# Residual stack of RNN, state-space and LSTM layers over four sequences

A Trainium2 kernel in raw Bass, and a series of changes to it. Each change is traced through the code, then its result is given.

The kernel walks 1024 tokens of four sequences in 32 chunks of `CT` = 32 steps. It is software-pipelined: in chunk i the RNN runs chunk i, the state-space layer chunk i - 1, the LSTM chunk i - 2 and the output layer chunk i - 3. In every RNN or LSTM step after the layer's first, the tensor engine multiplies the split state in `hrs` or `hls` by resident weights into PSUM. The Vector engine transposes and sums the partial products, ScalarE applies the activations, and Pool copies the next step's inputs into `tr` and `tr_r`. Two alternating semaphore sets order these engines; SP clears the previous chunk's set once four engines have raised `arrive`, then releases each engine through `go`.

## The inputs

The reference program's inputs, by name, type and shape:

~~~text
x: float32 [4, 1024, 512]
cond_1024: float32 [4, 512]
L0_cond_Wx: float32 [512, 512]
L0_cond_Wh: float32 [512, 512]
L0_cond_b: float32 [512]
L1_cond_conv_b: float32 [512]
L1_cond_Wp: float32 [512, 128]
L1_cond_bp: float32 [128]
L1_cond_Ws: float32 [512, 64]
L1_cond_bs: float32 [64]
L1_cond_A_log: float32 [64]
L1_cond_dt_log: float32 [64]
L1_cond_Wo: float32 [64, 512]
L1_cond_bo: float32 [512]
L2_cond_Wx: float32 [512, 2048]
L2_cond_Wh: float32 [512, 2048]
L2_cond_b: float32 [2048]
L3_cond_base_layer: float32 [512, 512]
L3_cond_w1: float32 [512, 512]
L3_cond_b1: float32 [512]
L3_cond_w2: float32 [512, 8192]
L3_cond_b2: float32 [8192]
L3_cond_ln_g: float32 [512]
L3_cond_ln_b: float32 [512]
~~~

## The kernel

This version passes the check below. Parts that the changes do not touch are left out, as marked.

~~~python
import numpy as np
import concourse.bass as bass
from concourse import mybir
from contextlib import ExitStack
F32 = mybir.dt.float32
F16 = mybir.dt.float16
U32 = mybir.dt.uint32
ALU = mybir.AluOpType
ACT = mybir.ActivationFunctionType
AX = mybir.AxisListType
RMAX = bass.bass_isa.ReduceOp.max
P = 128
NB, T, D = 4, 1024, 512
CT = 32
NCH = T // CT
TOK = NB * CT
KB = D // P
QC = 32
NQ = P // QC
G = 4
GB = G * KB
NS = 64
TAPS = 4
RANK = 8
LN_EPS = 1e-5
H_SCALE = 4096.0
R_SCALE = 8192.0
NH = 2
HB = KB // NH
HG = G * HB
HW = HG * QC
RW = KB * QC
LO = 16
XS = 2 * LO
PIECES = [(a, a + 4) for a in range(0, CT, 4)]
# ... lines 36 to 38 left out
WQ = W2C // NQ
DP = WQ // RANK
W2BUFS = 3
VROWS = 56
XT_STEP = 4
HALO_STEP = 14
OUT_STEPS = [11, 28, 29, 30]
OUT_FREE_STEP = 8
SSM_MMS = [("u", TAPS - 1, b) for b in range(KB)] + [(c, k, b) for c in "BC" for k in range(TAPS) for b in range(KB)]
SSM_CUTS = [0, 8, 16, 24, 32, 32, 36]
EXP_STEP = 2
SERIES_STEP = 3
CT_STEP = 6
L0_STEPS = [6, 7, 8, 10]
X1_STEP = 6
WO_STEP = 9
X2_STEP = 10
HOLD_STEPS = [31]
HS = CT * NB // 2
HT = HS // 2
LOG1P = (1.9999999998028126, 0.66666679307440023, 0.39998690902876916, 0.28620722106320493, 0.21393250697162652, 0.24413067815745709)
ARRIVE_STEP = 20
L2_STEP = 12
W1_STEP = 1
GELU_STEP = 2
W2_STEPS = [5 + -(-5 * q // 4) for q in range(W2N)]
LMAX_STEP = 5
LMAX_W = 1024
LMAX_N = KB * G * D // LMAX_W
LSCALE_STEP = LMAX_STEP + LMAX_N
LSPLIT_STEP = LSCALE_STEP + 3
H0_STEPS = [LSPLIT_STEP + G * (k + 1) for k in range(KB)]
WPK_STEP = 3
CB_STEP = 9
SSM_PREP_STEP = CT - 1
LAYER_STEP = CT
FIRST_HOLD = 6
def chunk_work(i):
    return dict(rnn=0 <= i < NCH, l0=i >= 0 and i + 1 < NCH, l0_after=i >= 0 and i + 2 < NCH, mid=1 <= i <= NCH,
                lstm=2 <= i <= NCH + 1, out=3 <= i <= NCH + 2)
FIRST_FULL, LAST_FULL = 4, NCH - 3
assert (LAST_FULL + 1 - FIRST_FULL) % 2 == 0
HEAD = list(range(0, FIRST_FULL))
TAIL = list(range(LAST_FULL + 1, NCH + 3))
def resid_stack_kernel(nc, x, cond, l0_Wx, l0_Wh, l0_b, conv_b, Wp, bp, Ws, bs, A_log, dt_log, Wo, bo,
                       l2_Wx, l2_Wh, l2_b, base, w1, b1, w2, b2, ln_g, ln_b, out):
    ctx = ExitStack()
    with ctx:
        def sb(name, shape, dt=F32):
            return ctx.enter_context(nc.sbuf_tensor(name, shape, dt))
        def pb(name):
            return ctx.enter_context(nc.psum_tensor(name, [P, 512], F32))
        def sem(name):
            return ctx.enter_context(nc.semaphore(name))
        stage = sb("stage", [P, 3 * 2048])
        def reuse(at):
            return stage[:, at * KB * TOK:(at + 1) * KB * TOK]
        whl = sb("lstm_Wh_parts", [P, KB, NH, 2, NQ, HW], F16)
# ... lines 97 to 129 left out
        def hidden(v):
            return v.rearrange("p (b t n) -> p b t n", b=KB, t=CT)
        HALO = TAPS - 1
# ... lines 133 to 149 left out
        prod = [sb(f"lstm_ig_fc{h}", [P, 2, HB * NB]) for h in range(NH)]
        o_s = [sb(f"lstm_o_scaled{h}", [P, HB * NB]) for h in range(NH)]
        tc = [sb(f"lstm_tanh_c{h}", [P, HB * NB]) for h in range(NH)]
        zabs, zmax, ez, den, rden, sr, qr, bt, ct, drive, pol_a, pol_b, st_ = [
            stage[:, 3 * 512 + HS * q:3 * 512 + HS * (q + 1)] for q in range(13)]
        wpk = stage[:, 6 * 512:10 * 512].rearrange("p (k b c) -> p k b c", k=TAPS, b=KB)
        y = stage[:, 11 * 512:11 * 512 + HS]
        states = st_.rearrange("p (t n) -> p t n", n=2)
        wo_pad = sb("ssm_Wo_by_half", [P, 2, D])
        st0 = sb("state0", [P, 2])
        spw = sb("softplus_work", [P, 9, 2])
        whl32 = wxl
        xl_flat = [t[:, :, :, :].rearrange("p t g n -> p (t g n)") for t in xl]
        w1s = xl_flat[1].rearrange("p (k n) -> p k n", k=KB)
        w2s = [layer[:, q, :, :].rearrange("p k d -> p (k d)") for q in range(W2BUFS)]
# ... lines 165 to 174 left out
        psL0, psL1, psR, psOut, psX, psS, psA, psB = [pb(n) for n in
            ("ps_lstm0", "ps_lstm1", "ps_rnn", "ps_out", "ps_x", "ps_ssm", "ps_lstm_in_a", "ps_lstm_in_b")]
        psL = (psL0, psL1)
        arg_r = psR[:, RW:RW + KB * NB].rearrange("p (g n) -> p g n", n=NB)
        arg = [psL0[:, HW + h * HG * NB:HW + (h + 1) * HG * NB].rearrange("p (g n) -> p g n", n=NB) for h in range(NH)]
        psI = (psA, psB)
        d_rnnw, d_rnnx, d_x0, d_rows, d_crow, d_lstmw, d_w1, d_wx, d_ssm, d_xab, d_base, d_b2 = [sem(n) for n in
            ("d_rnnw", "d_rnnx", "d_x0", "d_rows", "d_crow", "d_lstmw", "d_w1", "d_wx", "d_ssm", "d_xab", "d_base", "d_b2")]
        d_w2 = [sem(f"d_w2_{q}") for q in range(W2BUFS)]
        q_id, q_vec, q_cleared = [sem(n) for n in ("q_id", "vec_chain", "cleared")]
        (rows_mm, x0_mm, x0_t, xr0_mm, rmax, rmax_all, r_scaled, r_hi, r_split, rnn_h0_mm, ln_var, ln_std, ln_rows, ln_mm, ln_t,
         w1_mm, hm_t, hm_ready, w2_mm, xw_ready, lmax_s, lmax_all, l_scaled, l_src, l_hi, l_split, lstm_h0_mm, ab_exp,
         ssm_consts, layer_mm, layer_ready, wpk_ready, cb_mm, cb_ready, lmax_row, lmax_top) = [sem(n) for n in (
# ... lines 188 to 190 left out
            "layer_mm", "layer_ready", "wpk_ready", "cb_mm", "cb_ready", "lstm_max_row", "lstm_max_top")]
        arrive = sem("engines_arrived")
        x_arrived = sem("x_arrived")
        go = {e: sem(f"go_{e}") for e in ("pe", "act", "vec", "pool")}
        names = [f"{n}{h}" for h in range(NH) for n in ("lstm_mm", "lstm_summed", "lstm_gated", "lstm_cell", "lstm_tanhc",
                                                        "lstm_h_ready", "lstm_in_ready")]
        names += ["rnn_mm", "rnn_x_filled", "rnn_summed", "rnn_tanh", "rnn_h_hi", "rnn_h_ready", "vec_done", "pool_done", "act_done",
                  "xT_mm", "xT_ready", "l0_mm", "l0_ready", "b_mm", "c_mm", "exp_ready", "ct_ready", "y_ready", "wo_mm",
                  "x2_ready", "l2_mm", "l2_ready", "out_mm", "out_ready", "out_stored", "x1_ready", "x3_ready", "next_x_arrived"]
        sets = [{n: sem(f"{n}_{e}") for n in names} for e in range(2)]
        set_range = []
        for e in range(2):
            nums = sorted(s.num for s in sets[e].values())
            assert nums == list(range(nums[0], nums[0] + len(nums)))
            set_range.append(range(nums[0], nums[-1] + 1))
        block = ctx.enter_context(nc.Block())
        def rows(w):
            return w.rearrange("(k p) n -> p k n", p=P)
        def pipeline(eng, body):
            for i in HEAD:
                body(i, i % 2, i, chunk_work(i), chunk_work(i - 1))
            with nc.Fori(FIRST_FULL, LAST_FULL, 2, engines=[eng.engine], hint_back_edge=True, head_slot={eng.engine: 0}) as i:
                for h in range(2):
                    body(i + h, (FIRST_FULL + h) % 2, None, chunk_work(FIRST_FULL + h), chunk_work(FIRST_FULL + 1))
            for i in TAIL:
                body(i, i % 2, i, chunk_work(i), chunk_work(i - 1))
        def next_chunk(eng, name):
            eng.wait_ge(go[name], 1)
            eng.sem_clear(go[name])
        @block.sync
        def _(sp):
            x_v = x.rearrange("n (i t) d -> i n t d", t=CT)
            out_v = out.rearrange("n (i t) d -> i n t d", t=CT)
            def load_w2(q):
                g, k = q // KB, q % KB
                sp.dma_start(w2s[q % W2BUFS], w2[P * k:P * (k + 1), W2C * g:W2C * (g + 1)]).then_inc(d_w2[q % W2BUFS], 16)
            sp.dma_start(xrow[:, :], x_v[0]).then_inc(d_x0, 16)
            sp.dma_start(whr32, rows(l0_Wh)).then_inc(d_rnnw, 16)
            sp.dma_start(wxr[:, :, :], rows(l0_Wx)).then_inc(d_rnnx, 16)
            sp.wait_ge(d_rows, 16 * 12)
            sp.dma_start(w1s, rows(w1)).then_inc(d_w1, 16)
            sp.dma_start(wp[:, :, :], rows(Wp)).then_inc(d_ssm, 16)
            sp.dma_start(ws[:, :, :], rows(Ws)).then_inc(d_ssm, 16)
            sp.wait_ge(q_id, 3)
            for h in range(2):
                sp.dma_start(wo_pad[NS * h:NS * (h + 1), h, :], Wo[:, :]).then_inc(d_ssm, 16)
            sp.dma_start(whl32[:, :, :], rows(l2_Wh)).then_inc(d_lstmw, 16)
            for q in range(W2BUFS - 1):
                load_w2(q)
            def body(i, par, known, w, p):
                S, S_last = sets[par], sets[1 - par]
                if known == 1:
                    sp.wait_ge(l_split, NH * KB * G)
                    sp.wait_ge(lstm_h0_mm, KB)
                    sp.dma_start(wxl[:, :, :], rows(l2_Wx)).then_inc(d_wx, 16)
                if w["l0_after"]:
                    sp.wait_ge(S["xT_mm"], 1)
                    sp.dma_start(xrow[:, :], x_v[i + 2]).then_inc(S["next_x_arrived"], 16)
                if known == 0:
                    sp.wait_ge(r_split, KB)
                    sp.wait_ge(rnn_h0_mm, 1)
                    for q in range(W2BUFS - 1, W2N):
                        if q >= W2BUFS:
                            sp.wait_ge(w2_mm, q - W2BUFS + 1)
                        load_w2(q)
                    sp.dma_start(baseI, rows(base)).then_inc(d_base, 16)
                    sp.wait_ge(w1_mm, 1)
                    for e, dst in ((0, xab[:, :, :]), (1, xbb)):
                        sp.wait_ge(xw_ready, W2G // 2 * (e + 1))
                        for q in range(NQ):
                            for n in range(NB):
                                sp.dma_start(dst[:, n, :].rearrange("r (a q d) -> r a q d", q=NQ, d=DP)[:, :, q, :],
                                             xw[QC * q + n:QC * q + n + 1, e, :, :, :]).then_inc(d_xab, 16)
                if p["out"]:
                    sp.wait_ge(S_last["out_stored"], 16 * NB)
                sp.wait_ge(arrive, 4)
                sp.sem_clear(set_range[1 - par])
                sp.sem_clear(arrive)
                for e in go.values():
                    sp.sem_inc(e, 1)
                if w["out"]:
                    sp.wait_ge(S["out_ready"], 1)
                    for n in range(NB):
                        sp.dma_start(out_v[i - 3, n], orow[CT * n:CT * (n + 1), :]).then_inc(S["out_stored"], 16)
            pipeline(sp, body)
            sp.wait_ge(sets[TAIL[-1] % 2]["out_stored"], 16 * NB)
        @block.gpsimd
        def _(pool):
            nc.gpsimd.memset(ident[:, :], 0.0).then_inc(q_id, 1)
            pool.wait_ge(q_id, 1)
            nc.gpsimd.affine_select(out=ident[:, :], in_=ident[:, :], compare_op=ALU.not_equal, fill=1.0, base=0,
                                    pattern=[[-1, P]], channel_multiplier=1).then_inc(q_id, 1)
            pool.wait_ge(q_id, 2)
            nc.gpsimd.memset(wo_pad[:, :, :], 0.0).then_inc(q_id, 1)
            pool.wait_ge(q_id, 3)
            pool.wait_ge(rmax, 1)
            nc.gpsimd.partition_all_reduce(wmaxa[:, 0:1], wmax[:, 0:1], P, RMAX).then_inc(rmax_all, 1)
            def body(_i, par, known, w, p):
                S, S_last = sets[par], sets[1 - par]
                n = [0]
                def step(ins):
                    n[0] += 1
                    ins.then_inc(S["pool_done"], 1)
                    pool.wait_ge(S["pool_done"], n[0])
                Q = nc.gpsimd
                def fill(s):
                    for h in range(NH):
                        if s >= 2:
                            pool.wait_ge(S[f"lstm_summed{h}"], s - 1)
                        elif p["lstm"]:
                            pool.wait_ge(S_last[f"lstm_summed{h}"], CT - 1 + s)
                        Q.tensor_copy(tr[h][s % 2][:, :, XS:XS + NB],
                                      xl[par][:, s, h * HG:(h + 1) * HG, :]).then_inc(S[f"lstm_in_ready{h}"], 1)
                def fill_rnn(s):
                    if s >= 2:
                        pool.wait_ge(S["rnn_summed"], s - 1)
                    else:
                        if p["rnn"]:
                            pool.wait_ge(S_last["rnn_summed"], CT - 1 + s)
                        if s == 0 and p["l0"]:
                            pool.wait_ge(S_last["l0_ready"], KB)
                        if s == 0 and known == 0:
                            pool.wait_ge(x0_t, 1 + KB)
                    Q.tensor_copy(tr_r[s % 2][:, :, XS:XS + NB], xr[par][:, :, s, :]).then_inc(S["rnn_x_filled"], 1)
                def x1_piece(a, z, par=par, S=S):
                    pool.wait_ge(S["rnn_tanh"], z)
                    Q.tensor_tensor(x1T[par][:, :, HALO + a:HALO + z, :], xT[par][:, :, a:z, :], hr[:, :, a:z, :], ALU.add
                                    ).then_inc(S["x1_ready"], 1)
                def x3_piece(a, z, par=par, S=S):
                    for h in range(NH):
                        pool.wait_ge(S[f"lstm_h_ready{h}"], z)
                    Q.tensor_tensor(x3s[par][:, :, a:z, :], x2s[par][:, :, a:z, :], hl[:, :, a:z, :], ALU.add
                                    ).then_inc(S["x3_ready"], 1)
                if w["lstm"]:
                    pool.wait_ge(S_last["l2_ready"], GB)
                if w["rnn"]:
                    fill_rnn(0)
# ... lines 328 to 356 left out
        def _(act):
# ... lines 358 to 377 left out
            act.dma_start(xrow[:, :], x.rearrange("n (i t) d -> i n t d", t=CT)[1]).then_inc(x_arrived, 16)
            nc.scalar.activation(stat[:, 6:7], stat[:, 2:3], ACT.Tanh).then_inc(ln_std, 1)
            act.wait_ge(r_scaled, 1)
            for k in range(KB):
                nc.scalar.activation(whr[:, k, 0, :, :].rearrange("p j (b c) -> p j b c", b=KB),
                                     whr32[:, k, :].rearrange("p (b j c) -> p j b c", b=KB, c=QC),
                                     ACT.Identity, scale=wscale[:, 0:1]).then_inc(r_hi, 1)
            act.wait_ge(r_scaled, 2)
            for m in range(KB):
                act.wait_ge(xr0_mm, m // 2 + 1)
                nc.scalar.activation(xr[0][:, m, :, :], (psA, psB)[m // 2][:, TOK * m:TOK * (m + 1)].rearrange("p (t n) -> p t n", n=NB),
                                     ACT.Identity, bias=b_rsc[:, m:m + 1], scale=xscale_r[:, :]).then_inc(x0_t, 1)
            gate_scale = act.alloc_register("gate_scale")
            rnn_scale = act.alloc_register("rnn_scale")
            act.reg_load(rnn_scale, unscale[0:1, 0:1].bitcast(U32))
            A = nc.scalar
            def body(_i, par, known, w, p):
                S, S_last = sets[par], sets[1 - par]
                def hidden_layer():
                    act.wait_ge(hm_t, 1)
                    for m in range(KB):
                        A.activation(hmT[:, m, 0:NB], hm_arg[:, m, 0:NB], ACT.Gelu, bias=b1T[:, m:m + 1]).then_inc(hm_ready, 1)
                def low_rank_rows(g):
                    act.wait_ge(w2_mm, KB * (g + 1))
                    A.activation(xw[:, g // (W2G // 2), :, g % (W2G // 2), :],
                                 (psB, psOut)[g % 2][:, 0:WQ].rearrange("p (d r) -> p r d", r=RANK), ACT.Copy).then_inc(xw_ready, 1)
                def lstm_weights(u):
                    k, g = u // G, u % G
                    src = whl32[:, k, g * D:(g + 1) * D]
                    if u == 0:
                        act.wait_ge(l_scaled, 1)
                    A.activation(src, src, ACT.Identity, scale=lgate[:, g // (G - 1):g // (G - 1) + 1]).then_inc(l_src, 1)
                    act.wait_ge(l_src, u + 1)
                    for h in range(NH):
                        A.activation(whl[:, k, h, 0, :, g * HB * QC:(g + 1) * HB * QC].rearrange("p j (b c) -> p j b c", b=HB),
                                     src.rearrange("p (h b j c) -> p h j b c", h=NH, b=HB, j=NQ)[:, h], ACT.Copy).then_inc(l_hi, 1)
                def gates(h, s):
                    act.wait_ge(S[f"lstm_summed{h}"], s + 1)
                    A.activation(gate[h][:, 0:G, :].rearrange("p g q -> p (g q)"), psL0[:, HW + h * HG * NB:HW + (h + 1) * HG * NB],
                                 ACT.Tanh, scale=gate_scale).then_inc(S[f"lstm_gated{h}"], 1)
                def out_gate(h, s):
                    act.wait_ge(S[f"lstm_gated{h}"], s + 1)
                    A.activation(o_s[h][:, :], gate[h][:, 2, :], ACT.Copy, scale=H_SCALE, bias=H_SCALE)
                def tanh_cell(h, s):
                    act.wait_ge(S[f"lstm_cell{h}"], s + 1)
                    A.activation(tc[h][:, :], cell[h], ACT.Tanh, scale=0.5).then_inc(S[f"lstm_tanhc{h}"], 1)
                for s in range(CT):
                    if w["lstm"]:
                        gates(0, s)
                        out_gate(0, s)
                        gates(1, s)
                        tanh_cell(0, s)
                        out_gate(1, s)
                        tanh_cell(1, s)
                    if s == 0 and p["rnn"]:
                        act.wait_ge(S_last["x1_ready"], len(PIECES))
                    if w["rnn"]:
                        act.wait_ge(S["rnn_summed"], s + 1)
                        A.activation(hr[:, :, s, :], arg_r, ACT.Tanh, scale=rnn_scale).then_inc(S["rnn_tanh"], 1)
                    if s == ARRIVE_STEP:
                        act.sem_inc(arrive, 1)
                    if known == 0:
# ... lines 440 to 445 left out
                        if WPK_STEP <= s < WPK_STEP + TAPS * KB // 2:
                            if s == WPK_STEP:
                                act.wait_ge(d_ssm, 16 * 4)
                            for u in range(2 * (s - WPK_STEP), 2 * (s - WPK_STEP + 1)):
                                k, b = u // KB, u % KB
                                A.activation(wpk[:, k, b, :], wp[:, b, :], ACT.Copy, scale=condT[:, b, k:k + 1]).then_inc(wpk_ready, 1)
                        if s == SSM_PREP_STEP - 1:
                            A.activation(spw[:, 0, :], ab, ACT.Abs).then_inc(ab_exp, 1)
                            act.wait_ge(ab_exp, 1)
                            A.activation(spw[:, 1, :], spw[:, 0, :], ACT.Exp, scale=-1.0).then_inc(ab_exp, 1)
                            act.reg_load(gate_scale, unscale[0:1, 1:2].bitcast(U32))
                    if w["l0"]:
# ... lines 458 to 462 left out
                        if s - 1 in L0_STEPS:
                            m = L0_STEPS.index(s - 1)
                            act.wait_ge(S["l0_mm"], m + 1)
                            A.activation(xr[1 - par][:, m, :, :],
                                         (psA, psX if known == 0 else psB)[m % 2][:, TOK * m:TOK * (m + 1)].rearrange("p (t n) -> p t n", n=NB),
                                         ACT.Identity, bias=b_rsc[:, m:m + 1], scale=xscale_r[:, :]).then_inc(S["l0_ready"], 1)
                    if w["mid"]:
                        if s == EXP_STEP:
# ... lines 471 to 506 left out
        def _(vec):
            n = [0]
            def prep(ins, wait=True):
                n[0] += 1
                ins.then_inc(q_vec, 1)
                if wait:
                    vec.wait_ge(q_vec, n[0])
            V = nc.vector
            CLEAR = [hrs[:, :, :], hls[:, :, :], cell[0], cell[1], st0[:, :], x1T[0][:, :, :, :], psL0[:, :], psL1[:, :], psR[:, :],
# ... lines 516 to 529 left out
            def scales(e, hs):
                prep(V.tensor_scalar(wpow[:, e:e + 1], wmaxa[:, e:e + 1], 1e-18, None, ALU.max))
                prep(V.tensor_scalar(wpow[:, e:e + 1].bitcast(U32), wpow[:, e:e + 1].bitcast(U32), 0x7F800000, None, ALU.bitwise_and))
                prep(V.tensor_scalar(wscale[:, e:e + 1].bitcast(U32), wpow[:, e:e + 1].bitcast(U32), 0x7F800000, None, ALU.bitwise_xor))
                prep(V.tensor_scalar(wscale[:, e:e + 1], wscale[:, e:e + 1], 4096.0, None, ALU.mult), wait=False)
                prep(V.tensor_scalar(unscale[:, e:e + 1], wpow[:, e:e + 1], 0.5 / 4096.0 / hs, None, ALU.mult))
# ... lines 536 to 560 left out
            def prepare(r):
# ... lines 562 to 601 left out
                if SSM_PREP_STEP <= r < SSM_PREP_STEP + 4:
                    a_exp, a_max, a_den, a_s, a_q, a_0, a_1 = [spw[:, q, :] for q in range(1, 8)]
                    if r == SSM_PREP_STEP:
                        vec.wait_ge(ab_exp, 2)
                        prep(V.tensor_scalar(a_max, ab, 0.0, None, ALU.max), wait=False)
                        prep(V.tensor_scalar(a_den, a_exp, 2.0, None, ALU.add))
                        prep(V.reciprocal(a_den, a_den))
# ... lines 609 to 618 left out
                    if r == SSM_PREP_STEP + 3:
# ... lines 620 to 622 left out
                        prep(V.memset(decay[:, :], 1.0))
                        V.tensor_scalar(decay[:, :], decay[:, :], decay1[:, :], None, ALU.mult).then_inc(ssm_consts, 1)
                if r == LAYER_STEP:
                    vec.wait_ge(d_base, 16)
                    vec.wait_ge(q_id, 2)
                    for b in range(KB):
                        d = baseI[:, b, P * b:P * (b + 1)]
                        prep(V.scalar_tensor_tensor(out=d, in0=ident[:, :], scalar=2.0, in1=d, op0=ALU.mult, op1=ALU.add), wait=(b == KB - 1))
                if r > LAYER_STEP and (r - LAYER_STEP) % 2 == 1:
                    u = (r - LAYER_STEP) // 2
# ... lines 633 to 635 left out
            def body(_i, par, known, w, p):
                S, S_last = sets[par], sets[1 - par]
                n = [0]
                def mark(ins):
                    n[0] += 1
                    ins.then_inc(S["vec_done"], 1)
                    return n[0]
                def half(t, h):
                    return t[:, h * HB:(h + 1) * HB]
                def transpose(h, s):
                    if known == 2 and s == 0:
                        vec.wait_ge(lstm_h0_mm, KB)
                    vec.wait_ge(S[f"lstm_mm{h}"], s + 1)
                    return mark(V.transpose(tr[h][s % 2][:, :, 0:QC], psL[h][:, 0:HW].rearrange("p (g c) -> p g c", c=QC)))
                def reduce(h, s, at):
                    vec.wait_ge(S["vec_done"], at)
                    three = tr[h][s % 2][:, :, :].rearrange("p g (s n) -> p g s n", n=NB)[:, :, 0:XS // NB + 1:LO // NB, :]
                    V.tensor_reduce(arg[h], three.rearrange("p g s n -> p g n s"), AX.X, ALU.add
                                    ).then_inc(S[f"lstm_summed{h}"], 1)
                def products(h, s):
                    vec.wait_ge(S[f"lstm_gated{h}"], s + 1)
                    return mark(V.scalar_tensor_tensor(out=prod[h][:, :, :], in0=gate[h][:, 0:2, :], scalar=1.0,
                                                       in1=gate[h][:, G - 1:G + 1, :], op0=ALU.add, op1=ALU.mult))
                def new_cell(h, at):
                    vec.wait_ge(S["vec_done"], at)
                    V.scalar_tensor_tensor(out=cell[h], in0=prod[h][:, 1, :], scalar=0.5, in1=prod[h][:, 0, :],
                                           op0=ALU.mult, op1=ALU.add).then_inc(S[f"lstm_cell{h}"], 1)
                def next_x_filled(h, s):
                    if s + 1 < CT:
                        vec.wait_ge(S[f"lstm_in_ready{h}"], s + 2)
                def tanh_done(h, s):
                    vec.wait_ge(S[f"lstm_tanhc{h}"], s + 1)
                o3 = [t[:, :].rearrange("p (b n) -> p b n", b=HB) for t in o_s]
                t3 = [t[:, :].rearrange("p (b n) -> p b n", b=HB) for t in tc]
                def h_part(h, s):
                    return mark(V.tensor_tensor(half(hl, h)[:, :, s, :], o3[h], t3[h], ALU.mult))
                def hi_part(h):
                    return mark(V.tensor_tensor(half(hls, h)[:, :, 0:NB], o3[h], t3[h], ALU.mult))
                def lo_part(h, s, at):
                    vec.wait_ge(S["vec_done"], at)
                    V.tensor_tensor(half(hls, h)[:, :, LO:LO + NB], half(hl, h)[:, :, s, :], half(hls, h)[:, :, 0:NB], ALU.subtract
                                    ).then_inc(S[f"lstm_h_ready{h}"], 1)
                def ssm_stage(s, part):
                    if s == SERIES_STEP and part == 0:
                        vec.wait_ge(S["exp_ready"], 1)
                        m_den[0] = mark(V.tensor_scalar(den, ez, 2.0, None, ALU.add))
                    if s == SERIES_STEP and part == 2:
                        vec.wait_ge(S["vec_done"], m_den[0])
                        mark(V.reciprocal(rden[:, 0:HT], den[:, 0:HT]))
                    if s == SERIES_STEP + 1 and part == 0:
                        m_den[0] = mark(V.reciprocal(rden[:, HT:HS], den[:, HT:HS]))
                    if s == SERIES_STEP + 1 and part == 2:
                        vec.wait_ge(S["vec_done"], m_den[0])
                        at = mark(V.tensor_tensor(sr, ez, rden, ALU.mult))
                        vec.wait_ge(S["vec_done"], at)
                        m_q[0] = mark(V.tensor_tensor(qr, sr, sr, ALU.mult))
                    if s == SERIES_STEP + 2 and part == 0:
                        vec.wait_ge(S["vec_done"], m_q[0])
                        m_p[0] = mark(V.tensor_scalar(pol_a, qr, LOG1P[5], None, ALU.mult))
                    if s == SERIES_STEP + 2 and part == 2:
                        series(pol_b, pol_a, LOG1P[4], qr)
                        series(pol_a, pol_b, LOG1P[3], qr)
                    if s == SERIES_STEP + 3 and part == 0:
                        series(pol_b, pol_a, LOG1P[2], qr)
                    if s == SERIES_STEP + 3 and part == 2:
                        series(pol_a, pol_b, LOG1P[1], qr)
                        series(pol_b, pol_a, LOG1P[0], sr)
                    if s == SERIES_STEP + 4 and part == 0:
                        vec.wait_ge(S["exp_ready"], 2)
                        vec.wait_ge(S["vec_done"], m_p[0])
                        m_p[0] = mark(V.tensor_tensor(bt, pol_b, zmax, ALU.add))
                    if s == SERIES_STEP + 4 and part == 2:
                        vec.wait_ge(S["vec_done"], m_p[0])
                        at = mark(V.scalar_tensor_tensor(out=drive, in0=psS[:, HS:2 * HS], scalar=b_u, in1=bt, op0=ALU.add, op1=ALU.mult))
                        vec.wait_ge(S["vec_done"], at)
                        scan(0)
                    if s == SERIES_STEP + 5 and part == 0:
                        m_p[0] = scan(1)
                    if s == SERIES_STEP + 5 and part == 2:
                        vec.wait_ge(S["vec_done"], m_p[0])
                        vec.wait_ge(S["ct_ready"], 1)
                        mark(V.tensor_copy(st0[:, :], states[:, CT - 1, :]))
                        V.scalar_tensor_tensor(out=y, in0=st_, scalar=spt[:, 1:2], in1=ct, op0=ALU.mult, op1=ALU.mult
                                               ).then_inc(S["y_ready"], 1)
                def series(out_, in_, c, x_):
                    vec.wait_ge(S["vec_done"], m_p[0])
                    m_p[0] = mark(V.scalar_tensor_tensor(out=out_, in0=in_, scalar=c, in1=x_, op0=ALU.add, op1=ALU.mult))
                def scan(j):
                    dv = drive.rearrange("p (t n) -> p t n", n=2)
                    return mark(V.tensor_tensor_scan(states[:, :, j], decay[:, :], dv[:, :, j], st0[:, j:j + 1], ALU.mult, ALU.add))
                m_den, m_q, m_p = [0], [0], [0]
                def transpose_rnn(s):
                    if known == 0 and s == 0:
                        vec.wait_ge(rnn_h0_mm, 1)
                    vec.wait_ge(S["rnn_x_filled"], s + 1)
                    vec.wait_ge(S["rnn_mm"], s + 1)
                    return mark(V.transpose(tr_r[s % 2][:, :, 0:QC], psR[:, 0:RW].rearrange("p (g c) -> p g c", c=QC)))
                def reduce_rnn(s, at):
                    vec.wait_ge(S["vec_done"], at)
                    three = tr_r[s % 2][:, :, :].rearrange("p g (s n) -> p g s n", n=NB)[:, :, 0:XS // NB + 1:LO // NB, :]
                    V.tensor_reduce(arg_r, three.rearrange("p g s n -> p g n s"), AX.X, ALU.add).then_inc(S["rnn_summed"], 1)
                def rnn_hi(S_, s):
                    vec.wait_ge(S_["rnn_tanh"], s + 1)
                    V.tensor_scalar(hrs[:, :, 0:NB], hr[:, :, s, :], R_SCALE, None, ALU.mult).then_inc(S_["rnn_h_hi"], 1)
                def rnn_lo(S_, s):
                    vec.wait_ge(S_["rnn_h_hi"], s + 1)
                    V.scalar_tensor_tensor(out=hrs[:, :, LO:LO + NB], in0=hr[:, :, s, :], scalar=R_SCALE, in1=hrs[:, :, 0:NB],
                                           op0=ALU.mult, op1=ALU.subtract).then_inc(S_["rnn_h_ready"], 1)
                carried = w["rnn"] and p["lstm"]
                if w["lstm"]:
                    for h in range(NH):
                        vec.wait_ge(S[f"lstm_in_ready{h}"], 1)
                if carried:
                    rnn_hi(S_last, CT - 1)
                for s in range(CT):
                    if s == ARRIVE_STEP:
                        vec.sem_inc(arrive, 1)
                    if w["mid"] and not w["lstm"]:
                        ssm_stage(s, 0)
                    if w["lstm"]:
                        at = transpose(0, s)
                        if s == 0 and carried:
                            rnn_lo(S_last, CT - 1)
                        reduce(0, s, at)
                        at = transpose(1, s)
                        p_at = products(0, s)
                        reduce(1, s, at)
                        new_cell(0, p_at)
                        if w["rnn"]:
# ... lines 765 to 775 left out
                        hi_part(1)
                        next_x_filled(1, s)
                        at = h_part(1, s)
                        if w["rnn"]:
                            reduce_rnn(s, r_at)
                        lo_part(1, s, at)
                    elif w["rnn"]:
                        r_at = transpose_rnn(s)
                        reduce_rnn(s, r_at)
                    if w["mid"]:
                        ssm_stage(s, 2)
                    if w["rnn"] and (s + 1 < CT or not w["lstm"]):
                        rnn_hi(S, s)
                        rnn_lo(S, s)
                    if known in (0, 1):
                        prepare(CT * known + s)
                next_chunk(vec, "vec")
            pipeline(vec, body)
        @block.tensor
        def _(pe):
            mm = nc.tensor.matmul
            def hold(n, bank=psS):
                for _ in range(n):
                    mm(bank[:, 3 * TOK:4 * TOK], ident[:, :], ident[:, :], start=True, stop=True)
            pe.wait_ge(q_id, 2)
            hold(FIRST_HOLD, psOut)
            pe.wait_ge(d_x0, 16)
# ... lines 803 to 805 left out
            pe.wait_ge(d_rows, 16 * 12)
            mm(psS[:, 0:VROWS], vrow[:, :], ident[0:VROWS, 0:VROWS], start=True, stop=True).then_inc(rows_mm, 1)
            for h in range(2):
                mm(psS[NS * h:NS * (h + 1), VROWS:VROWS + 5], nrow[:, :], ident[0:5, 0:5], start=True, stop=True,
                   tile_position=(0, NS * h)).then_inc(rows_mm, 1)
            hold(FIRST_HOLD, psOut)
            pe.wait_ge(x0_t, 1)
# ... lines 813 to 822 left out
            def light(r):
                s = r % CT
                if r < CT:
                    return (r > 0 and s not in (XT_STEP, CB_STEP) and r not in W2_STEPS and r not in H0_STEPS
                            and s not in L0_STEPS)
                return s == X2_STEP + 1
# ... lines 829 to 891 left out
            def body(_i, par, known, w, p):
                S, S_last = sets[par], sets[1 - par]
                for s in range(CT):
# ... lines 895 to 900 left out
                        def products(h, k, parts=(0, 1)):
                            for e in parts:
                                for j in range(NQ):
                                    ins = mm(psL[h][QC * j:QC * j + LO + NB, 0:HW], hls[:, k, :], whl[:, k, h, e, j, :],
                                             start=(k == 0 and e == 0), stop=(k == KB - 1 and e == 1), tile_position=(0, QC * j))
                            return ins
# ... lines 907 to 967 left out
                    if w["mid"] and s < len(SSM_CUTS) - 1:
                        if s == 0:
                            pe.wait_ge(S_last["x1_ready"], len(PIECES))
                            if known == 1:
                                pe.wait_ge(wpk_ready, TAPS * KB)
                            if p["mid"]:
                                pe.wait_ge(S_last["l2_ready"], GB)
                        for q in range(SSM_CUTS[s], SSM_CUTS[s + 1]):
                            c, k, b = SSM_MMS[q]
                            w_ = dict(u=ws[:, b, :], B=wpk[:, k, b, 0:NS], C=wpk[:, k, b, NS:2 * NS])[c]
                            first, end = (b == 0, b == KB - 1) if c == "u" else (k == 0 and b == 0, k == TAPS - 1 and b == KB - 1)
                            for h in range(2):
                                o_ = dict(u=psS[NS * h:NS * (h + 1), HS:2 * HS], B=psS[NS * h:NS * (h + 1), 0:HS],
                                          C=psB[NS * h:NS * (h + 1), 0:HS])[c]
# ... lines 982 to 1003 left out
                           start=(b == 0), stop=False)
                    if s in HOLD_STEPS and known != 1:
                        hold(3)
                    elif known in (0, 1) and light(CT * known + s):
                        hold(3)
                    if w["mid"] and s == WO_STEP:
                        pe.wait_ge(S["y_ready"], 1)
                        for b in range(KB):
                            o_ = psX[:, TOK * b:TOK * (b + 1)].rearrange("p (t n) -> p t n", n=NB)
                            for h in range(2):
                                last = mm(o_[:, :, 2 * h:2 * h + 2], wo_pad[:, h, P * b:P * (b + 1)],
                                          y.rearrange("p (t n) -> p t n", n=2), start=False, stop=(b == KB - 1 and h == 1))
                        last.then_inc(S["wo_mm"], 1)
                    if w["mid"] and L2_STEP <= s < L2_STEP + GB:
                        u = s - L2_STEP
                        g, b = u // KB, u % KB
                        if u == 0:
                            if known == 1:
# ... lines 1022 to 1033 left out
            pipeline(pe, body)
def x_transpose(mm, xrow, psX, ident, b):
    w_ = xrow[:, P * b:P * (b + 1)]
    return mm(psX[:, TOK * b:TOK * (b + 1)], w_, ident[:, :], start=True, stop=True)
def rnn_in(mm, wxr, xT, psI, m, k):
    w_ = wxr[:, k, P * m:P * (m + 1)]
    return mm(psI[:, TOK * m:TOK * (m + 1)], w_, xT[:, k, :, :].rearrange("p t n -> p (t n)"),
              start=(k == 0), stop=(k == KB - 1))
N_CLEAR = 13
_INS = ['x', 'cond_1024', 'L0_cond_Wx', 'L0_cond_Wh', 'L0_cond_b', 'L1_cond_conv_b', 'L1_cond_Wp', 'L1_cond_bp',
# ... lines 1044 to 1046 left out
def kernel(**inputs):
# ... lines 1048 to 1051 left out
    for name in _INS:
        a = np.ascontiguousarray(inputs[name])
        arrays[f"in_{name}"] = a
        args.append(nc.dram_tensor(f"in_{name}", a.shape, mybir.dt.from_np(a.dtype), kind="ExternalInput").ap())
    out = nc.dram_tensor("out_0", (NB, T, D), F32, kind="ExternalOutput").ap()
# ... lines 1057 to 1060 left out
~~~

## The check

Each version is built for the chip and then run in the instruction-level simulator with its race detector on. The run must end, and the outputs must be finite and agree with the reference within bounds. A version can fail by a data race (a PSUM bank conflict among them), a semaphore race, a deadlock, NaN or inf, wrong values, a read of memory that it has not written, or a refusal by the build. The simulator fills memory that was never written with NaN and refuses most reads of bytes that still belong to an earlier tile.

## Change 1, to the kernel above

This one passes the check and is taken as given; some later changes start from it.

~~~diff
--- before.py
+++ after.py
@@ -42,18 +42,18 @@
 VROWS = 56
 XT_STEP = 4
 HALO_STEP = 14
-OUT_STEPS = [11, 28, 29, 30]
+OUT_STEPS = [5, 11, 28, 29]
 OUT_FREE_STEP = 8
 SSM_MMS = [("u", TAPS - 1, b) for b in range(KB)] + [(c, k, b) for c in "BC" for k in range(TAPS) for b in range(KB)]
-SSM_CUTS = [0, 8, 16, 24, 32, 32, 36]
+SSM_CUTS = [0, 9, 18, 27, 36]
 EXP_STEP = 2
 SERIES_STEP = 3
-CT_STEP = 6
+CT_STEP = 5
 L0_STEPS = [6, 7, 8, 10]
 X1_STEP = 6
 WO_STEP = 9
 X2_STEP = 10
-HOLD_STEPS = [31]
+HOLD_STEPS = [30, 31]
 HS = CT * NB // 2
 HT = HS // 2
 LOG1P = (1.9999999998028126, 0.66666679307440023, 0.39998690902876916, 0.28620722106320493, 0.21393250697162652, 0.24413067815745709)
@@ -153,9 +153,9 @@
         zabs, zmax, ez, den, rden, sr, qr, bt, ct, drive, pol_a, pol_b, st_ = [
             stage[:, 3 * 512 + HS * q:3 * 512 + HS * (q + 1)] for q in range(13)]
         wpk = stage[:, 6 * 512:10 * 512].rearrange("p (k b c) -> p k b c", k=TAPS, b=KB)
-        y = stage[:, 11 * 512:11 * 512 + HS]
+        wo2 = stage[:, 10 * 512:11 * 512]
+        y = stage[:, 11 * 512:11 * 512 + TOK].rearrange("p (t n) -> p t n", n=NB)
         states = st_.rearrange("p (t n) -> p t n", n=2)
-        wo_pad = sb("ssm_Wo_by_half", [P, 2, D])
         st0 = sb("state0", [P, 2])
         spw = sb("softplus_work", [P, 9, 2])
         whl32 = wxl
@@ -207,12 +207,7 @@
         def rows(w):
             return w.rearrange("(k p) n -> p k n", p=P)
         def pipeline(eng, body):
-            for i in HEAD:
-                body(i, i % 2, i, chunk_work(i), chunk_work(i - 1))
-            with nc.Fori(FIRST_FULL, LAST_FULL, 2, engines=[eng.engine], hint_back_edge=True, head_slot={eng.engine: 0}) as i:
-                for h in range(2):
-                    body(i + h, (FIRST_FULL + h) % 2, None, chunk_work(FIRST_FULL + h), chunk_work(FIRST_FULL + 1))
-            for i in TAIL:
+            for i in range(NCH + 3):
                 body(i, i % 2, i, chunk_work(i), chunk_work(i - 1))
         def next_chunk(eng, name):
             eng.wait_ge(go[name], 1)
@@ -231,9 +226,8 @@
             sp.dma_start(w1s, rows(w1)).then_inc(d_w1, 16)
             sp.dma_start(wp[:, :, :], rows(Wp)).then_inc(d_ssm, 16)
             sp.dma_start(ws[:, :, :], rows(Ws)).then_inc(d_ssm, 16)
-            sp.wait_ge(q_id, 3)
             for h in range(2):
-                sp.dma_start(wo_pad[NS * h:NS * (h + 1), h, :], Wo[:, :]).then_inc(d_ssm, 16)
+                sp.dma_start(wo2[NS * h:NS * (h + 1), :], Wo[:, :]).then_inc(d_ssm, 16)
             sp.dma_start(whl32[:, :, :], rows(l2_Wh)).then_inc(d_lstmw, 16)
             for q in range(W2BUFS - 1):
                 load_w2(q)
@@ -281,7 +275,7 @@
             nc.gpsimd.affine_select(out=ident[:, :], in_=ident[:, :], compare_op=ALU.not_equal, fill=1.0, base=0,
                                     pattern=[[-1, P]], channel_multiplier=1).then_inc(q_id, 1)
             pool.wait_ge(q_id, 2)
-            nc.gpsimd.memset(wo_pad[:, :, :], 0.0).then_inc(q_id, 1)
+            nc.gpsimd.memset(y, 0.0).then_inc(q_id, 1)
             pool.wait_ge(q_id, 3)
             pool.wait_ge(rmax, 1)
             nc.gpsimd.partition_all_reduce(wmaxa[:, 0:1], wmax[:, 0:1], P, RMAX).then_inc(rmax_all, 1)
@@ -645,6 +639,8 @@
                 def transpose(h, s):
                     if known == 2 and s == 0:
                         vec.wait_ge(lstm_h0_mm, KB)
+                    if s == 0:
+                        vec.wait_ge(S[f"lstm_in_ready{h}"], 1)
                     vec.wait_ge(S[f"lstm_mm{h}"], s + 1)
                     return mark(V.transpose(tr[h][s % 2][:, :, 0:QC], psL[h][:, 0:HW].rearrange("p (g c) -> p g c", c=QC)))
                 def reduce(h, s, at):
@@ -715,8 +711,13 @@
                         vec.wait_ge(S["vec_done"], m_p[0])
                         vec.wait_ge(S["ct_ready"], 1)
                         mark(V.tensor_copy(st0[:, :], states[:, CT - 1, :]))
-                        V.scalar_tensor_tensor(out=y, in0=st_, scalar=spt[:, 1:2], in1=ct, op0=ALU.mult, op1=ALU.mult
-                                               ).then_inc(S["y_ready"], 1)
+                        if known == 1:
+                            vec.wait_ge(q_id, 3)
+                        for h in range(2):
+                            own = slice(NS * h, NS * (h + 1))
+                            V.scalar_tensor_tensor(out=y[own, :, 2 * h:2 * h + 2], in0=states[own], scalar=spt[own, 1:2],
+                                                   in1=ct.rearrange("p (t n) -> p t n", n=2)[own], op0=ALU.mult, op1=ALU.mult
+                                                   ).then_inc(S["y_ready"], 1)
                 def series(out_, in_, c, x_):
                     vec.wait_ge(S["vec_done"], m_p[0])
                     m_p[0] = mark(V.scalar_tensor_tensor(out=out_, in0=in_, scalar=c, in1=x_, op0=ALU.add, op1=ALU.mult))
@@ -1007,12 +1008,10 @@
                     elif known in (0, 1) and light(CT * known + s):
                         hold(3)
                     if w["mid"] and s == WO_STEP:
-                        pe.wait_ge(S["y_ready"], 1)
+                        pe.wait_ge(S["y_ready"], 2)
                         for b in range(KB):
-                            o_ = psX[:, TOK * b:TOK * (b + 1)].rearrange("p (t n) -> p t n", n=NB)
-                            for h in range(2):
-                                last = mm(o_[:, :, 2 * h:2 * h + 2], wo_pad[:, h, P * b:P * (b + 1)],
-                                          y.rearrange("p (t n) -> p t n", n=2), start=False, stop=(b == KB - 1 and h == 1))
+                            last = mm(psX[:, TOK * b:TOK * (b + 1)], wo2[:, P * b:P * (b + 1)], y.rearrange("p t n -> p (t n)"),
+                                      start=False, stop=(b == KB - 1))
                         last.then_inc(S["wo_mm"], 1)
                     if w["mid"] and L2_STEP <= s < L2_STEP + GB:
                         u = s - L2_STEP
~~~

## Change 2, on top of change 1

~~~diff
--- before.py
+++ after.py
@@ -178,6 +178,7 @@
         arg_r = psR[:, RW:RW + KB * NB].rearrange("p (g n) -> p g n", n=NB)
         arg = [psL0[:, HW + h * HG * NB:HW + (h + 1) * HG * NB].rearrange("p (g n) -> p g n", n=NB) for h in range(NH)]
         psI = (psA, psB)
+        cell_p = [psL1[:, HW:HW + HB * NB], psR[:, RW + KB * NB:RW + KB * NB + HB * NB]]
         d_rnnw, d_rnnx, d_x0, d_rows, d_crow, d_lstmw, d_w1, d_wx, d_ssm, d_xab, d_base, d_b2 = [sem(n) for n in
             ("d_rnnw", "d_rnnx", "d_x0", "d_rows", "d_crow", "d_lstmw", "d_w1", "d_wx", "d_ssm", "d_xab", "d_base", "d_b2")]
         d_w2 = [sem(f"d_w2_{q}") for q in range(W2BUFS)]
@@ -194,7 +195,7 @@
         go = {e: sem(f"go_{e}") for e in ("pe", "act", "vec", "pool")}
         names = [f"{n}{h}" for h in range(NH) for n in ("lstm_mm", "lstm_summed", "lstm_gated", "lstm_cell", "lstm_tanhc",
                                                         "lstm_h_ready", "lstm_in_ready")]
-        names += ["rnn_mm", "rnn_x_filled", "rnn_summed", "rnn_tanh", "rnn_h_hi", "rnn_h_ready", "vec_done", "pool_done", "act_done",
+        names += ["rnn_mm", "rnn_x_filled", "rnn_summed", "rnn_tanh", "rnn_h_ready", "vec_done", "pool_done", "act_done",
                   "xT_mm", "xT_ready", "l0_mm", "l0_ready", "b_mm", "c_mm", "exp_ready", "ct_ready", "y_ready", "wo_mm",
                   "x2_ready", "l2_mm", "l2_ready", "out_mm", "out_ready", "out_stored", "x1_ready", "x3_ready", "next_x_arrived"]
         sets = [{n: sem(f"{n}_{e}") for n in names} for e in range(2)]
@@ -207,7 +208,12 @@
         def rows(w):
             return w.rearrange("(k p) n -> p k n", p=P)
         def pipeline(eng, body):
-            for i in range(NCH + 3):
+            for i in HEAD:
+                body(i, i % 2, i, chunk_work(i), chunk_work(i - 1))
+            with nc.Fori(FIRST_FULL, LAST_FULL, 2, engines=[eng.engine], hint_back_edge=True, head_slot={eng.engine: 0}) as i:
+                for h in range(2):
+                    body(i + h, (FIRST_FULL + h) % 2, None, chunk_work(FIRST_FULL + h), chunk_work(FIRST_FULL + 1))
+            for i in TAIL:
                 body(i, i % 2, i, chunk_work(i), chunk_work(i - 1))
         def next_chunk(eng, name):
             eng.wait_ge(go[name], 1)
@@ -735,19 +741,6 @@
                     vec.wait_ge(S["vec_done"], at)
                     three = tr_r[s % 2][:, :, :].rearrange("p g (s n) -> p g s n", n=NB)[:, :, 0:XS // NB + 1:LO // NB, :]
                     V.tensor_reduce(arg_r, three.rearrange("p g s n -> p g n s"), AX.X, ALU.add).then_inc(S["rnn_summed"], 1)
-                def rnn_hi(S_, s):
-                    vec.wait_ge(S_["rnn_tanh"], s + 1)
-                    V.tensor_scalar(hrs[:, :, 0:NB], hr[:, :, s, :], R_SCALE, None, ALU.mult).then_inc(S_["rnn_h_hi"], 1)
-                def rnn_lo(S_, s):
-                    vec.wait_ge(S_["rnn_h_hi"], s + 1)
-                    V.scalar_tensor_tensor(out=hrs[:, :, LO:LO + NB], in0=hr[:, :, s, :], scalar=R_SCALE, in1=hrs[:, :, 0:NB],
-                                           op0=ALU.mult, op1=ALU.subtract).then_inc(S_["rnn_h_ready"], 1)
-                carried = w["rnn"] and p["lstm"]
-                if w["lstm"]:
-                    for h in range(NH):
-                        vec.wait_ge(S[f"lstm_in_ready{h}"], 1)
-                if carried:
-                    rnn_hi(S_last, CT - 1)
                 for s in range(CT):
                     if s == ARRIVE_STEP:
                         vec.sem_inc(arrive, 1)
@@ -755,8 +748,6 @@
                         ssm_stage(s, 0)
                     if w["lstm"]:
                         at = transpose(0, s)
-                        if s == 0 and carried:
-                            rnn_lo(S_last, CT - 1)
                         reduce(0, s, at)
                         at = transpose(1, s)
                         p_at = products(0, s)
@@ -785,9 +776,12 @@
                         reduce_rnn(s, r_at)
                     if w["mid"]:
                         ssm_stage(s, 2)
-                    if w["rnn"] and (s + 1 < CT or not w["lstm"]):
-                        rnn_hi(S, s)
-                        rnn_lo(S, s)
+                    if w["rnn"]:
+                        vec.wait_ge(S["rnn_tanh"], s + 1)
+                        at = mark(V.tensor_scalar(hrs[:, :, 0:NB], hr[:, :, s, :], R_SCALE, None, ALU.mult))
+                        vec.wait_ge(S["vec_done"], at)
+                        V.scalar_tensor_tensor(out=hrs[:, :, LO:LO + NB], in0=hr[:, :, s, :], scalar=R_SCALE, in1=hrs[:, :, 0:NB],
+                                               op0=ALU.mult, op1=ALU.subtract).then_inc(S["rnn_h_ready"], 1)
                     if known in (0, 1):
                         prepare(CT * known + s)
                 next_chunk(vec, "vec")
~~~

The change restores the `nc.Fori` loop, splits each RNN state into `hrs` at the end of its own step, drops `rnn_h_hi`, and defines an unused `cell_p`. Two things are to be checked: whether both parts of `hrs` are written in order before the matmuls read them, also across chunks, and whether every wait in the looped `body` matches counts of the same chunk's semaphore set.

`transpose_rnn(s)` waits `S["rnn_mm"]` to `s + 1`, `reduce_rnn` then raises `rnn_summed`, ScalarE's `Tanh` waits for that count and raises `rnn_tanh`, and the new lines wait `S["rnn_tanh"]` to `s + 1`. The matmuls counted for step s have therefore ended before columns `0:NB` of `hrs` are rewritten. That write goes through `mark`, and `vec.wait_ge(S["vec_done"], at)` holds the subtract until it has landed. Only the subtract raises `rnn_h_ready`, so one increment stands for both parts. Step 31 now runs in its own chunk: all 32 increments fall in `S`, ahead of `next_chunk`.

`FIRST_FULL` 4 and `LAST_FULL` 29 give 13 trips of two chunks. `par` is 0 and 1, and `chunk_work` sets every flag for chunks 3 to 29, so `w` and `p` are right on each trip. `n = [0]` restarts in each `body` and SP clears `set_range[1 - par]` every chunk, so immediates such as `s + 1` keep their meaning. `transpose` still waits `lstm_in_ready` at step 0, and `rnn_h_hi` leaves together with the two helpers that used it.

Verdict: it passes the check.

Result: the version passed the check.

## Change 3, on top of change 1

~~~diff
--- before.py
+++ after.py
@@ -207,7 +207,12 @@
         def rows(w):
             return w.rearrange("(k p) n -> p k n", p=P)
         def pipeline(eng, body):
-            for i in range(NCH + 3):
+            for i in HEAD:
+                body(i, i % 2, i, chunk_work(i), chunk_work(i - 1))
+            with nc.Fori(FIRST_FULL, LAST_FULL, 2, engines=[eng.engine], hint_back_edge=True, head_slot={eng.engine: 0}) as i:
+                for h in range(2):
+                    body(i + h, (FIRST_FULL + h) % 2, None, chunk_work(FIRST_FULL + h), chunk_work(FIRST_FULL + 1))
+            for i in TAIL:
                 body(i, i % 2, i, chunk_work(i), chunk_work(i - 1))
         def next_chunk(eng, name):
             eng.wait_ge(go[name], 1)
@@ -743,9 +748,6 @@
                     V.scalar_tensor_tensor(out=hrs[:, :, LO:LO + NB], in0=hr[:, :, s, :], scalar=R_SCALE, in1=hrs[:, :, 0:NB],
                                            op0=ALU.mult, op1=ALU.subtract).then_inc(S_["rnn_h_ready"], 1)
                 carried = w["rnn"] and p["lstm"]
-                if w["lstm"]:
-                    for h in range(NH):
-                        vec.wait_ge(S[f"lstm_in_ready{h}"], 1)
                 if carried:
                     rnn_hi(S_last, CT - 1)
                 for s in range(CT):
~~~

The change restores the `nc.Fori` loop and removes the `lstm_in_ready` waits ahead of the step loop, leaving those in `transpose`. Two things are to be checked: whether `tr[h][0]` holds its input columns before `reduce` reads them at step 0, and whether the carried `rnn_hi` and `rnn_lo` writes to `hrs` stay ordered against the matmuls and the clearing of `S_last`.

`reduce(h, 0, at)` picks groups 0, 4 and 8 of four columns of `tr[h][0]`: 0:4, 16:20 and 32:36. The last are the columns that Pool's `fill(0)` writes at `XS:XS + NB` before raising `lstm_in_ready`. `transpose(h, 0)` waits that semaphore to 1 and stands ahead of `reduce(h, ...)` for both halves; `V.transpose` itself writes only columns 0 to 31. The input columns are there when they are read.

`rnn_hi(S_last, CT - 1)` waits `S_last["rnn_tanh"]` to 32. That count follows `rnn_summed`, whose `reduce_rnn` stood behind the wait on `rnn_mm` at 32, so the matmuls on the old `hrs` have ended. `rnn_lo` waits `rnn_h_hi` to 32 before it raises `rnn_h_ready`. Both are issued by step 0, while Vector raises `arrive` at step 20 and SP clears `S_last` only after four arrivals.

The removed waits now stand later in Vector's queue, so nothing is blocked that was free. The loop covers chunks 4 to 29 in 13 trips, with every `chunk_work` flag set and `par` 0 then 1.

Verdict: it passes the check.

Result: the version passed the check.

## Change 4, on top of change 2

~~~diff
--- before.py
+++ after.py
@@ -660,8 +660,11 @@
                                                        in1=gate[h][:, G - 1:G + 1, :], op0=ALU.add, op1=ALU.mult))
                 def new_cell(h, at):
                     vec.wait_ge(S["vec_done"], at)
-                    V.scalar_tensor_tensor(out=cell[h], in0=prod[h][:, 1, :], scalar=0.5, in1=prod[h][:, 0, :],
+                    V.scalar_tensor_tensor(out=cell_p[h], in0=prod[h][:, 1, :], scalar=0.5, in1=prod[h][:, 0, :],
                                            op0=ALU.mult, op1=ALU.add).then_inc(S[f"lstm_cell{h}"], 1)
+                def keep_cell(h):
+                    return mark(V.scalar_tensor_tensor(out=cell[h], in0=prod[h][:, 1, :], scalar=0.5, in1=prod[h][:, 0, :],
+                                                       op0=ALU.mult, op1=ALU.add))
                 def next_x_filled(h, s):
                     if s + 1 < CT:
                         vec.wait_ge(S[f"lstm_in_ready{h}"], s + 2)
@@ -771,6 +774,8 @@
                         if w["rnn"]:
                             reduce_rnn(s, r_at)
                         lo_part(1, s, at)
+                        keep_cell(0)
+                        kept_at = keep_cell(1)
                     elif w["rnn"]:
                         r_at = transpose_rnn(s)
                         reduce_rnn(s, r_at)
@@ -784,6 +789,8 @@
                                                op0=ALU.mult, op1=ALU.subtract).then_inc(S["rnn_h_ready"], 1)
                     if known in (0, 1):
                         prepare(CT * known + s)
+                if w["lstm"]:
+                    vec.wait_ge(S["vec_done"], kept_at)
                 next_chunk(vec, "vec")
             pipeline(vec, body)
         @block.tensor
~~~

The change makes `new_cell` write the cell state to `cell_p` in PSUM and adds `keep_cell`, which computes the same state into `cell` at the end of the step. Two things are to be checked: whether `keep_cell` has landed before the next step's `products` reads the state, and whether `tanh_cell`, after its wait on `lstm_cell`, reads the state of its own step.

Both `keep_cell` calls go through `mark` in step s, and `transpose(0, s + 1)` takes a higher mark. `reduce(0, s + 1, at)` waits `vec_done` to that higher count, which needs every earlier increment, and it stands ahead of `products(0, s + 1)`. At a chunk's end `vec.wait_ge(S["vec_done"], kept_at)` gives the same order. The state has landed before `products` reads it.

`tanh_cell(h, s)` waits `lstm_cell` to `s + 1`. The instruction that raises it is `new_cell`, whose output is now `cell_p[h]`. The activation still reads `cell[h]`: `A.activation(tc[h][:, :], cell[h], ACT.Tanh, scale=0.5)`. Step s writes `cell[h]` only in `keep_cell`, behind `lo_part(1, s, at)`, which needs `h_part(1, s)` and hence the `tc[1]` that `tanh_cell(1, s)` produces.

At the read, `cell[h]` therefore holds the state of step s - 1. `h_part` and `hi_part` multiply the output gate of step s by the tanh of the previous cell state, in every LSTM step, and `hls` feeds that back. Nothing is unordered or unwritten; the numbers are finite and wrong.

Verdict: it gives wrong values.

Result: the version gave wrong values.

~~~text
output 0 (4, 1024, 512): relative error 1.394e-01 (under 2e-2 is asked for); farthest at (1, 495, 13): 8.695362091064453 for -26.202695846557617
~~~

## Change 5, on top of change 1

~~~diff
--- before.py
+++ after.py
@@ -639,8 +639,6 @@
                 def transpose(h, s):
                     if known == 2 and s == 0:
                         vec.wait_ge(lstm_h0_mm, KB)
-                    if s == 0:
-                        vec.wait_ge(S[f"lstm_in_ready{h}"], 1)
                     vec.wait_ge(S[f"lstm_mm{h}"], s + 1)
                     return mark(V.transpose(tr[h][s % 2][:, :, 0:QC], psL[h][:, 0:HW].rearrange("p (g c) -> p g c", c=QC)))
                 def reduce(h, s, at):
~~~

The change removes from `transpose` the step 0 wait on `lstm_in_ready`, leaving the waits at the head of the Vector engine's `body`. Two things are to be checked: whether the waits at the head of `body` run in every chunk that calls `transpose`, and whether `reduce` at step 0 reads `tr[h][0]` only after `fill(0)` has written its input columns.

Ahead of `for s in range(CT)`, the Vector `body` has `if w["lstm"]:` and, for h = 0 and 1, `vec.wait_ge(S[f"lstm_in_ready{h}"], 1)`. Both calls `transpose(0, s)` and `transpose(1, s)` stand under `if w["lstm"]:` with the same `w` and the same `S`. `chunk_work` sets that flag for chunks 2 to 33, so in each of these 32 chunks the two waits come first.

`fill(0)` copies into columns `XS:XS + NB`, 32 to 35, of `tr[h][0]` and raises `lstm_in_ready`. `next_x_filled(h, s)` waits `s + 2` for the input of step s + 1, so count 1 belongs to step 0. `reduce(h, 0, at)` reads columns 0:4, 16:20 and 32:36 and stands behind the head waits in Vector's stream; `V.transpose` writes only columns 0 to 31.

The semaphore cannot fall back in between. SP clears this set in the following chunk, after Vector's `arrive` at step 20 there. Once the head wait has passed, the deleted one would have found the same count already reached.

Verdict: it passes the check.

Result: the version passed the check.
